# A change to a kernel

A Trainium2 kernel in raw Bass. Each change is traced through the code before it is run; then its result is given, and at the end why.

## The inputs

The reference program's inputs, by name, type and shape:

~~~text
x: float32 [4, 256, 256]
fside_BxSxS_0: float32 [4, 256, 256]
cond_512: float32 [4, 64]
L0_cond_w: float32 [256]
L0_cond_u: float32 [256]
L0_attn_w_qkv: float32 [256, 8192]
L0_attn_w_z: float32 [256, 4096]
L0_attn_w_b: float32 [256, 32]
L0_attn_w_a: float32 [256, 32]
L0_attn_conv_w: float32 [8192, 4]
L0_attn_dt_bias: float32 [32]
L0_attn_a_log: float32 [32]
L0_attn_norm_w: float32 [128]
L0_attn_w_out: float32 [4096, 256]
L0_cond2_w: float32 [256]
L0_cond2_u: float32 [256]
L0_ffn_gate_w: float32 [64, 256]
L0_ffn_gate_bias: float32 [64]
L0_ffn_w1: float32 [64, 64, 256]
L0_ffn_w2: float32 [64, 256, 64]
L0_ffn_shared_up: float32 [256, 256]
L0_ffn_shared_down: float32 [256, 256]
L1_cond_w: float32 [256]
L1_cond_u: float32 [256]
L1_attn_W_in: float32 [1024, 256]
L1_attn_conv_w: float32 [512, 512]
L1_attn_W_x: float32 [160, 512]
L1_attn_W_dt: float32 [512, 128]
L1_attn_b_dt: float32 [512]
L1_attn_D: float32 [512]
L1_attn_W_out: float32 [256, 512]
L1_cond2_w: float32 [256]
L1_cond2_u: float32 [256]
L1_ffn_w_router: float32 [256, 8]
L1_ffn_w_fc: float32 [8, 256, 256]
L1_ffn_w_proj: float32 [8, 256, 256]
~~~

## The kernel

This version passes the check below. Parts that the changes do not touch are left out, as marked.

~~~python
from contextlib import ExitStack
import math
import concourse.bass as bass
from concourse import mybir
# ... lines 5 to 11 stand in the diff
B, T, C = 4, 256, 256
CT = C // P
NT = B * T
TT = NT // P
HALF = 512
NH = NT // HALF
NGATES = 4
NKH, NVH, HD = 16, 32, 128
GK, GV = 2, 4
NG = NKH // GK
NF = 2 * GK + GV
KS = 4
PAIRS = GV * B
SB = 32
CAP = 30.0
# ... lines 27 to 29 left out
class Chain:
    def __init__(self, eng, sem, base=0):
        self.eng, self.sem, self.base, self.n = eng, sem, base, 0
    def __call__(self, ins):
        self.need(self.issue(ins))
    def issue(self, ins):
        self.n += 1
        ins.then_inc(self.sem, 1)
        return self.n
    def need(self, n):
        self.eng.wait_ge(self.sem, self.base + n)
def halves(h):
    return slice(h * HALF, (h + 1) * HALF)
def by_seq(ap, nb=B):
    return ap.rearrange("p (b t) -> p b t", b=nb)
def front_part(a, env, keep, room):
# ... lines 46 to 53 stand in the diff
        return room["pairs"][k].rearrange("p (c t) -> p c t", c=CT)
    f, fm, eu, ownv, sig, nf, df, nb, db = (pair(k) for k in range(9))
    ek, ekv = ([psum[:, 4 * c + at:4 * c + at + 2, :].rearrange("p h x -> p (h x)") for c in range(CT)] for at in (0, 2))
    taken = [0]
    def scratch(*shape):
        n = math.prod(shape)
        part = room["scratch"][:, taken[0]:taken[0] + n]
# ... lines 61 to 83 stand in the diff
        sp.dma_start(f[:, 1, :], a["fT"][P:2 * P, :]).then_inc(f_in[1], 16)
        sp.dma_start(xT[:], a["xT"].rearrange("(c p) n -> p c n", p=P)).then_inc(x_in, 16)
# ... lines 86 to 98 stand in the diff
        pool.memset(cols[:, 1:2], HD * 1e-12).then_inc(consts_set, 1)
        step = Chain(pool, pool_step)
        for c in range(CT):
# ... lines 102 to 105 left out
            step(pool.tensor_tensor(ownv[:, c, :], eu[:, c, :], f[:, c, :], ALU.mult))
            if c == 1:
# ... lines 108 to 127 stand in the diff
        act.preload_act_table_set("natural_log_exp_and_others")
        def into_bank(c):
            act.wait_ge(least_ready, 2 * c + 1)
            act.activation(ek[c], fm[:, c, :], ACT.Exp).then_inc(exps_ready, 1)
        def into_own(c):
            act.activation(fm[:, c, :], fm[:, c, :], ACT.Exp)
            act.wait_ge(least_ready, 2 * c + 2)
            act.activation(eu[:, c, :], eu[:, c, :], ACT.Exp).then_inc(exps_ready, 1)
        act.wait_ge(wu_in, 16)
        act.activation(ew, wu[:, 0:2, :].rearrange("p g c -> p (g c)"), ACT.Exp).then_inc(decay_exps, 1)
        act.wait_ge(decay_exps, 1)
        act.activation(dw, ew, ACT.Exp, scale=-1.0).then_inc(decay_exps, 1)
        into_bank(0)
        act.wait_ge(tsum_ready, 1)
        act.activation(es, tsum, ACT.Exp, scale=-1.0).then_inc(decay_exps, 1)
# ... lines 143 to 149 stand in the diff
        act.wait_ge(sig_ready, 1)
        act.wait_ge(tout_ready, 1)
        for b in range(B):
            part = sig[:, :, b * T:(b + 1) * T]
            act.activation(part, part, ACT.Copy, scale=tout[:, b:b + 1]).then_inc(sig_ready, 1)
# ... lines 155 to 160 left out
    def gains(act):
# ... lines 162 to 166 left out
        act.activation(beta[:], beta[:], ACT.Exp, scale=-1.0).then_inc(beta_step, 1)
    def soft(act):
        act.wait_ge(soft_step, 2)
        act.activation(e, mag, ACT.Exp, scale=-1.0).then_inc(soft_ready, 1)
        act.wait_ge(soft_ready, 1)
        act.activation(l, e, ACT.Ln, bias=1.0).then_inc(soft_ready, 1)
    def take_rows(act):
        act.wait_ge(sums_full, 1)
# ... lines 175 to 181 stand in the diff
            dve.tensor_scalar(fm[:, c, :], f[:, c, :], CAP, None, ALU.min).then_inc(least_ready, 1)
        def least_own(c):
            dve.tensor_scalar(eu[:, c, :], f[:, c, :], wu[:, NGATES, c:c + 1], CAP, ALU.add, ALU.min).then_inc(least_ready, 1)
# ... lines 185 to 232 left out
        scan(1, nf, ekv, 1).then_inc(fwd_ready, 1)
# ... lines 234 to 236 left out
        step.issue(scan(1, nb, ekv, -1))
        denominator(1)
# ... lines 239 to 245 stand in the diff
        dve.scalar_tensor_tensor(mag, pre, -1.0, pre, ALU.mult, ALU.max).then_inc(soft_step, 1)
    def middle(dve):
        step = Chain(dve, soft_step, 2)
# ... lines 249 to 286 stand in the diff
BLOCKS = 12
SLICE_STEPS = 13
# ... lines 289 to 296 stand in the diff
    wf = sb("wf", [P, CT, NF, P])
    wz = env["wz"]
    wo = sb("wo", [P, GV, C])
# ... lines 300 to 306 stand in the diff
    lk, u2, iu = (sb(n, [P, GK, TT]) for n in ("ln_k2", "u2", "inv_u"))
    z = sb("z", [P, GV, TT, HD])
# ... lines 309 to 315 stand in the diff
    mt = sb("mt", [P, SB, SB])
    xp = mt[:].rearrange("p (v k) c -> p v k c", v=GV)
    inv = rs[:].rearrange("p n x -> p (n x)")[:, 0:SB * SB].rearrange("p (i c) -> p i c", i=SB)
    t64 = sb("t64", [P, PAIRS * 2, 2 * SB])
# ... lines 320 to 346 stand in the diff
    def load_features(sp, p):
        sp.dma_start(wf[:], a["wf"][ds(p, 1), :, :, :, :].rearrange("o p c f n -> (o p) c f n")).then_inc(wf_in, 16)
    front = front_part(a, env, keep, dict(
# ... lines 350 to 356 stand in the diff
        slot = n - SHARED_TAPS
        return zs[:, slot // NH, halves(slot % NH)]
# ... lines 359 to 364 left out
    def groups(eng, group):
        for g in range(NG):
            group(g, g == 0, g == NG - 1)
    def sync(sp):
        def load_slice(k):
            c, s = slice_of(k)
# ... lines 371 to 391 stand in the diff
        sp.wait_ge(gate_full, NG * NU)
        sp.wait_ge(gram_full, NG * GK * B)
        sp.wait_ge(qsq_ready, NG * 4)
    def values_read(sp):
        sp.wait_ge(z_ready, NG * NU)
        sp.wait_ge(gate_out, 16 * NG)
    def tensor(pe):
# ... lines 399 to 420 left out
        def rms(g, n):
# ... lines 422 to 432 left out
        def gram(g, n):
            kh, s = n // B, n % B
            b0, b1 = (2, 3) if n % 2 == 0 else (0, 1)
            qk = feat[:, 2 * kh:2 * kh + 2, :]
            t0, t1 = s * T, s * T + P
# ... lines 438 to 458 stand in the diff
            for t in range(4):
                last = pe.transpose(banks[b][:, t * P:(t + 1) * P], conv[:, n, t * P:(t + 1) * P], ident[:])
            last.then_inc(turn_full, 1)
        def gate(g, n):
# ... lines 463 to 474 left out
        def merge32(v):
            for k in range(TT):
                n, at = v * TT + k, slice(k * SB, (k + 1) * SB)
                for q in (0, 64):
                    r = slice(q + SB, q + 2 * SB)
                    last = pe.matmul(banks[2 + v][q:q + SB, at], xp[r, v, k, :], invT[r, n, :], start=True, stop=True,
                                     skip_group_check=True)
# ... lines 482 to 496 left out
        def cross(v):
# ... lines 498 to 501 left out
        def mix(g, n):
# ... lines 503 to 510 left out
            last.then_inc(mix_full, 1)
        def group(g, first, last_group):
            p = g + 1
            before = g * NU
            EV = g * EVICTS
            pe.wait_ge(feat_ready, g * NF * NH + HF)
# ... lines 517 to 540 stand in the diff
                    if n == 5:
                        pe.wait_ge(og_ready, before)
                    output(g - 1, (n - 1) // 4, 4 + (n - 1) // 4, (n - 1) % 4)
                elif n + 1 < NU:
                    if HF + n <= SHARED_TAPS:
                        pe.wait_ge(conv_ready, HF + n)
                    else:
                        pe.wait_ge(tapped, 2 * (HF + n))
# ... lines 549 to 556 stand in the diff
            for n in range(NU):
                if n == 0:
                    pe.wait_ge(m_ready, (g + 1) * PAIRS)
# ... lines 560 to 575 left out
            def filler(n, c):
                if last_group:
                    return
# ... lines 579 to 587 stand in the diff
            pe.wait_ge(tr_ready, g * TURNS + 1)
            for v in range(GV):
# ... lines 590 to 594 left out
            pe.wait_ge(tr_ready, g * TURNS + 2)
# ... lines 596 to 687 left out
    def scalar(act):
        def own_tap(p, n):
# ... lines 690 to 692 left out
            act.activation(conv[:, n % HF, :], banks[bank_of(p, n)][:], ACT.Copy,
                           scale=taps[:, ORDER[n // NH], KS - 1:KS]).then_inc(conv0_ready, 1)
# ... lines 695 to 714 left out
        def square_q(g, first):
            if not first:
                act.wait_ge(sum_ready, g * NU)
            for kh in range(GK):
                for h in range(NH):
                    act.activation(qsq[:, kh, halves(h)], feat[:, 2 * kh, halves(h)], ACT.Square,
                                   scale=KQ ** 0.5).then_inc(qsq_ready, 1)
        def decays(g, first, n):
# ... lines 723 to 734 stand in the diff
            for q in range(4):
                r = slice(q * SB, (q + 1) * SB)
                to = blocks[r, :, :].rearrange("p (v t) i -> p v t i", v=GV)
                of = by_tile[r, :, :, 2 * P + q * SB:2 * P + (q + 1) * SB].rearrange("p (v s) t i -> p v (s t) i", v=GV)
                act.activation(to[:, 2 * kh:2 * kh + 2, t0:t1, :], of[:, 2 * kh:2 * kh + 2, t0:t1, :],
                               ACT.Copy).then_inc(blocks_ready, 1)
        def root(g, first, n):
# ... lines 742 to 747 left out
            act.wait_ge(ln_done, g * NU + n + 1)
            act.activation(rs[:, n % 3, :], rs[:, n % 3, :], ACT.Exp, scale=-0.5).then_inc(rs_ready, 1)
        def take_v(g, n):
            v, h = n // NH, n % NH
            act.wait_ge(turn_full, g * NU + n + 1)
            for t in range(4):
                tt = 4 * h + t
                last = act.activation(z[:, v, tt, :], banks[2 + n % 4][:, t * P:(t + 1) * P], ACT.Copy,
# ... lines 756 to 768 stand in the diff
                if not last_group:
                    own_tap(p, n)
# ... lines 771 to 777 stand in the diff
                    own_and_last(HF + n + 1)
# ... lines 779 to 900 left out
    def vector(dve):
# ... lines 902 to 916 left out
        def convolve_two(n):
            acc, src = by_seq(conv[:, n % HF, :], 2), by_seq(banks[bank_of(0, n)][:], 2)
            dve.wait_ge(conv0_ready, n + 1)
            for k in (1, 2):
                if k > 1:
                    dve.wait_ge(tapped, 2 * n + k - 1)
                dve.scalar_tensor_tensor(acc[:, :, k:], src[:, :, 0:T - k], taps[:, ORDER[n // NH], KS - 1 - k:KS - k],
                                         acc[:, :, k:], ALU.mult, ALU.add).then_inc(tapped, 1)
        def add_output(g, u, b):
            c, h = u // NH, u % NH
            dve.wait_ge(out_full, g * 4 + u + 1)
            dve.tensor_tensor(xT[:, c, halves(h)], xT[:, c, halves(h)], banks[b][:], ALU.add).then_inc(out_added, 1)
        def take_heads(p):
# ... lines 930 to 936 stand in the diff
            dve.tensor_tensor(ccol[:].rearrange("p (k r) t -> p k r t", k=GK),
                              bcol[:].rearrange("p (k r) t -> p k r t", k=GK),
                              u2[:].unsqueeze(2).to_broadcast([P, GK, 2, TT]), ALU.mult).then_inc(heads_done, 1)
        def normalize(g, n):
            dve.wait_ge(rs_ready, g * NU + n + 1)
            r = rs[:, n % 3, :]
            dve.scalar_tensor_tensor(r, banks[2 + n % 4][:], norm_w[:, 0:1], r, ALU.mult, ALU.mult).then_inc(og_ready, 1)
        def slice_part(k, u):
            c, b = k // B, k % B
            ekv, num, den, back = spare
            f, ek, own = gb[:, 0, :], gb[:, 1, :], gb[:, 2, :]
            dec = fac[:, 1, c, b:b + 1].to_broadcast([P, T])
            step = Chain(dve, slice_step, k * SLICE_STEPS)
            step.n = (0, 0, 3, 4, 5, 6, 8, 9, 10, 11, 13)[u]
            if u == 0:
                dve.wait_ge(slice_in, 16 * (k + 1))
# ... lines 953 to 961 stand in the diff
            elif u == 2:
                step(dve.tensor_tensor_scan(den, dec, ek, 0.0, ALU.mult, ALU.add))
            elif u == 3:
                step(dve.tensor_tensor_scan(num, dec, ekv, 0.0, ALU.mult, ALU.add))
            elif u == 4:
                step(dve.tensor_tensor_scan(back[:, ::-1], dec, ek[:, ::-1], 0.0, ALU.mult, ALU.add))
            elif u == 5:
# ... lines 969 to 986 stand in the diff
                take_taps(p)
            dve.wait_ge(heads_done, g * 2 + 2)
            if not first:
                normalize(g - 1, 7)
            for n in range(GK * B):
                kh, s = n // B, n % B
# ... lines 993 to 999 stand in the diff
                                             banks[b0][:].rearrange("p (a i) -> p a i", a=2),
                                             ccol[:, v, 2 * s:2 * s + 1],
                                             d[:, 0:T].unsqueeze(1).to_broadcast([P, 2, T]), ALU.mult, ALU.mult)
# ... lines 1003 to 1014 left out
            if not first:
                add_output(g - 1, 0, 4)
# ... lines 1017 to 1023 stand in the diff
                n = rows.stop - rows.start
                t = tmp[:, room:room + n * (j + 1)].rearrange("p (i c) -> p i c", i=n)
                return t, dve.tensor_tensor(t, mt[:, j, rows].unsqueeze(2).to_broadcast([P, n, j + 1]),
                                            inv[:, j, 0:j + 1].unsqueeze(1).to_broadcast([P, n, j + 1]), ALU.mult)
            for j in range(SB - 1):
# ... lines 1029 to 1034 left out
                t0, ins = outer(j, upper, 0)
                ins.then_inc(inv_step, 1)
                if j < SB - 2:
                    if j > 0:
                        dve.wait_ge(inv_step, done + 4 * j)
                    t1, ins = outer(j, lower, SB * SB // 2)
# ... lines 1041 to 1116 left out
    def gpsimd(pool):
        pool.memset(t64[:], 0.0).then_inc(zeroed, 1)
        front["gpsimd"](pool)
        def add(g, n):
            pool.wait_ge(sq_ready, g * NU + n + 1)
            out = sq[:, n % 3, :]
            pool.tensor_tensor(out, out, qsq[:, n // 4, halves(n % NH)], ALU.add).then_inc(sum_ready, 1)
        def multiply(g, n):
            out = zs[:, n // NH, halves(n % NH)]
            pool.wait_ge(og_ready, g * NU + n + 1)
            pool.tensor_tensor(out, out, rs[:, n % 3, :], ALU.mult).then_inc(gated, 1)
        def add_tap(n):
            pool.wait_ge(tapped, 2 * (n + 1))
# ... lines 1130 to 1148 stand in the diff
            pool.sem_inc(pool_passed, 1)
            for q in range(2):
                r = slice(q * SB, (q + 1) * SB)
                pool.tensor_copy(t64[r, :, r], invU[r, :, :]).then_inc(t64_set, 1)
            pool.wait_ge(tr_ready, (g + 1) * TURNS)
# ... lines 1154 to 1157 left out
            pool.wait_ge(qsq_ready, (g + 1) * 4)
            for n in range(NU):
# ... lines 1160 to 1167 stand in the diff
                features_read=features_read, values_read=values_read)
def border(env, number, name, gate, sig, opened):
    xT, rT, x_added = env["xT"], env["rT"], env["x_added"]
    sig_ready, r_ready = env["sem"](name + "sig_ready"), env["sem"](name + "r_ready")
# ... lines 1172 to 1193 left out
def late_gates(nc, ctx, a, env, named):
    def sb(n, shape, dt=F32):
        return ctx.enter_context(nc.sbuf_tensor("late_" + n, shape, dt))
    G = 2
# ... lines 1198 to 1200 left out
    wu, cond = sb("wu", [P, 2 * NGATES, CT]), sb("cond", [P, B, 64])
    tsum, tf, tout, thalf = (sb(n, [P, B]) for n in ("tsum", "tf", "tout", "thalf"))
# ... lines 1203 to 1206 left out
    ekv, own, ownv = sb("ekv", [P, T]), sb("own", [P, G, T]), sb("ownv", [P, G, T])
# ... lines 1208 to 1230 left out
        step = Chain(dve, step_done)
# ... lines 1232 to 1241 left out
    def part(dve, k, u):
        step = Chain(dve, step_done, BEFORE_SLICES + k * SLICE_STEPS)
        step.n = (0, 2, 2, 4, 5, 6, 10, 11)[u]
# ... lines 1245 to 1256 left out
        elif u in (3, 4):
            to_num, to_den, way = ((nf, df, 1), (nb, db, -1))[u - 3]
            for g in range(G):
                dec = now[:, g:g + 1].to_broadcast([P, T])
# ... lines 1261 to 1277 left out
def moe_phase(nc, ctx, a, env, which, prior):
    sem, banks, rT, ident = (env[k] for k in ("sem", "banks", "rT", "ident"))
    name = f"ffn{which}_"
    E, TOP = ((64, 6), (8, 2))[which]
# ... lines 1282 to 1285 left out
    def sb(n, shape, dt=F32):
        return ctx.enter_context(nc.sbuf_tensor(name + n, shape, dt))
# ... lines 1288 to 1300 left out
    gate = side[:, CT * NT:].rearrange("p (c n) -> p c n", c=CT) if which == 0 else env["gates"][:, 1, :, :]
    chunk = env["feat"][:].rearrange("p n x -> p (n x)").rearrange("p (s k n) -> p s k n", s=SLOTS, k=4)
    small = env["wz"][:].rearrange("p c v n -> p (c v n)")
    rw, bias = small[:, 0:CT * E].rearrange("p (c e) -> p c e", c=CT), small[:, CT * E:CT * E + E]
# ... lines 1305 to 1309 left out
    masked, marked = sb("masked", [P, TT, E + pad]), sb("marked", [P, TT, E + pad])
# ... lines 1311 to 1318 left out
    small_in, chunk_done = (named(n) for n in ("small_in", "chunk_done"))
# ... lines 1320 to 1350 left out
    def sync(sp, ahead_of=None):
# ... lines 1352 to 1399 left out
        def units(c, j, first=0):
# ... lines 1401 to 1434 left out
        step = Chain(dve, dve_step)
# ... lines 1436 to 1468 left out
        for tt in range(TT):
# ... lines 1470 to 1476 left out
        for tt in range(TT):
# ... lines 1478 to 1517 left out
    def tensor(pe):
# ... lines 1519 to 1537 left out
        def turn(four, j, ahead=True, opens=False, ends=False):
# ... lines 1539 to 1581 left out
def mixer_phase(nc, ctx, a, env):
    sem, banks, rT = (env[k] for k in ("sem", "banks", "rT"))
    NI = 4
    def sb(n, shape, dt=F32):
        return ctx.enter_context(nc.sbuf_tensor("mixer_" + n, shape, dt))
# ... lines 1587 to 1591 left out
    NU = NI * NH
# ... lines 1593 to 1654 left out
def layers_kernel(nc, a, out):
    with ExitStack() as ctx:
        def sem(name):
            return ctx.enter_context(nc.semaphore(name))
        def sb(name, shape, dt=F32):
            return ctx.enter_context(nc.sbuf_tensor(name, shape, dt))
        env = dict(sem=sem)
        env["psum"] = ctx.enter_context(nc.psum_tensor("bank", [P, 8, 512], F32))
        env["banks"] = [env["psum"][:, i, :] for i in range(8)]
        env["xT"], env["rT"] = sb("xT", [P, CT, NT]), sb("rT", [P, CT, NT])
        env["ident"], env["ones"], env["cols"] = sb("ident", [P, P]), sb("ones", [P, P]), sb("cols", [P, 2])
        env["gate_dram"] = nc.dram_tensor("gate_dram", (P, CT, NT), F32).ap()
        env["consts_in"], env["consts_set"] = sem("consts_in"), sem("consts_set")
        env["wz"] = sb("wz", [P, CT, GV, P])
        env["conv"], env["feat"] = sb("conv", [P, HF, HALF]), sb("feat", [P, 2 * GK, NT])
        env["x_added"] = sem("x_added")
        phase_end, out_done = sem("phase_end"), sem("out_done")
# ... lines 1672 to 1679 stand in the diff
        env["gates"] = sb("gates", [P, 2, CT, NT])
        env["mixer"] = {n: sb("mixer_" + n, shape) for n, shape in (
# ... lines 1682 to 1748 left out
def laid_out(inputs):
# ... lines 1750 to 1761 left out
        first = w1.reshape(CT, P, -1, 2 * P).transpose(2, 1, 0, 3)
        return np.concatenate([first, w2.reshape(-1, 2, P, C).transpose(0, 2, 1, 3)], 2)
    def spread(experts, width, n, parts, first=0):
# ... lines 1765 to 1769 left out
    d = {
# ... lines 1771 to 1791 left out
        "ident": np.eye(P, dtype=f4), "eye3": np.tile(np.eye(NVH, dtype=f4), (3, 1)),
# ... lines 1793 to 1810 left out
~~~

## The check

Each version is built for the chip and then run in the instruction-level simulator with its race detector on. The run must end, and the outputs must be finite and agree with the reference within bounds. A version can fail by a data race, a semaphore race, a deadlock, NaN or inf, wrong values, a read of memory that it has not written, or a refusal by the build. The simulator fills memory that was never written with NaN and refuses most reads of bytes that still belong to an earlier tile.

## Change 1, to the kernel above

~~~diff
--- before.py
+++ after.py
@@ -5,7 +5,6 @@
 ALU = mybir.AluOpType
 ACT = mybir.ActivationFunctionType
 F32 = mybir.dt.float32
-BF16 = mybir.dt.bfloat16
 AX_X = mybir.AxisListType.X
 ds = bass.ds
 P = 128
@@ -46,8 +45,7 @@
     sem, xT, rT, ones, cols, ident = (env[k] for k in ("sem", "xT", "rT", "ones", "cols", "ident"))
     banks, psum = env["banks"], env["psum"]
     consts_in, consts_set = env["consts_in"], env["consts_set"]
-    beta, neg_g, rows, eye3, mask, identb, wu, tout, fac = (
-        keep[k] for k in ("beta", "neg_g", "rows", "eye3", "mask", "identb", "wu", "tout", "fac"))
+    beta, neg_g, mask, wu, tout, fac = (keep[k] for k in ("beta", "neg_g", "mask", "wu", "tout", "fac"))
     taps_all, norm_w, load_features = room["taps_all"], room["norm_w"], room["load_features"]
     small_in = room["small_in"]
     def pair(k):
@@ -61,23 +59,22 @@
         taken[0] += n
         names = "abc"[:len(shape)]
         return part.rearrange(f"p ({' '.join(names)}) -> p {' '.join(names)}", **dict(zip(names, shape)))
-    wba, cum, g3 = scratch(CT, 2 * NVH), scratch(2, P), scratch(TT, 3, NVH)
-    dtb, alog, ga, mask32 = scratch(NVH), scratch(NVH), scratch(NVH), scratch(P)
+    wba, cum = scratch(CT, 2 * NVH), scratch(2, P)
+    dtb, alog, ga = scratch(NVH), scratch(NVH), scratch(NVH)
     pre, mag, e, l, sp_, g = (scratch(TT, NVH) for _ in range(6))
-    grow = scratch(NT)[0:96, :]
+    grow = scratch(NT)[0:NVH, :]
     cond = room["cond"][:, 0:B * 64].rearrange("p (b t) -> p b t", b=B)
     tsum, es, tf, thalf, ew, dw = (room["small"][:, k * 4:k * 4 + 4] for k in range(6))
     f_in = [sem(f"f_in{c}") for c in range(CT)]
-    wu_in, cond_in, x_in, heads_in, decay_in = (sem(n) for n in ("wu_in", "cond_in", "x_in", "heads_in", "decay_in"))
+    wu_in, cond_in, x_in, heads_in = (sem(n) for n in ("wu_in", "cond_in", "x_in", "heads_in"))
     least_ready, exps_ready, tsum_ready, decay_exps, tout_ready, sig_ready = (
         sem(n) for n in ("least_ready", "exps_ready", "tsum_ready", "decay_exps", "tout_ready", "sig_ready"))
     fwd_ready, own_added, den_ready, rec_ready, r_ready = (
         sem(n) for n in ("fwd_ready", "own_added", "den_ready", "rec_ready", "r_ready"))
-    ba_full, beta_step, soft_step, soft_ready, sums_full, sums_read, rows_step = (
-        sem(n) for n in ("ba_full", "beta_step", "soft_step", "soft_ready", "sums_full", "sums_read", "rows_step"))
+    ba_full, beta_step, soft_step, soft_ready, sums_full, sums_read, rows_out = (
+        sem(n) for n in ("ba_full", "beta_step", "soft_step", "soft_ready", "sums_full", "sums_read", "rows_out"))
     dve_step, pool_step = sem("front_dve_step"), sem("front_pool_step")
     COLS_READ, ROWS_READ, SUM_BANKS = 1, 3, (5, 7)
-    COPIED, ROW_STEPS = 2, 6
     ba = banks[4].rearrange("p (t n) -> p t n", t=TT)
     def sync(sp):
         sp.dma_start(f[:, 0, :], a["fT"][0:P, :]).then_inc(f_in[0], 16)
@@ -86,13 +83,18 @@
         sp.dma_start(wba, a["wba"].rearrange("(c p) n -> p c n", p=P)).then_inc(heads_in, 16)
         sp.dma_start(dtb, a["dt_bias"].partition_broadcast(P)).then_inc(heads_in, 16)
         sp.dma_start(alog, a["a_log"].partition_broadcast(P)).then_inc(heads_in, 16)
+        sp.dma_start(cum, a["cum"]).then_inc(heads_in, 16)
+        sp.dma_start(mask[:], a["mask"]).then_inc(heads_in, 16)
         load_features(sp, 0)
         sp.dma_start(taps_all[:], a["taps"]).then_inc(small_in, 16)
-        sp.dma_start(cum, a["cum"]).then_inc(decay_in, 16)
-        sp.dma_start(mask32, a["mask"]).then_inc(decay_in, 16)
-        sp.dma_start(eye3[:], a["eye3"]).then_inc(decay_in, 16)
         sp.dma_start(ident[:], a["ident"]).then_inc(consts_in, 16)
         sp.dma_start(norm_w[:], a["norm_w"].rearrange("(p o) -> p o", o=1)).then_inc(small_in, 16)
+    def store_rows(sp):
+        by_tile = grow.rearrange("h (s r t) -> h s r t", s=B, r=2)
+        sp.wait_ge(sums_read, ROWS_READ)
+        sp.dma_start(room["rows_dram"][:, :, 0:2, :], by_tile).then_inc(rows_out, 16)
+        sp.dma_start(room["rows_dram"][:, :, 2, :], by_tile[:, :, 1, :]).then_inc(rows_out, 16)
+        sp.wait_ge(rows_out, 32)
     def gpsimd(pool):
         pool.memset(ones[:], 1.0).then_inc(consts_set, 1)
         pool.memset(cols[:, 0:1], 1e-6).then_inc(consts_set, 1)
@@ -108,20 +110,6 @@
                 pool.wait_ge(r_ready, 1)
             pool.wait_ge(fwd_ready, 2 * c + 2)
             pool.tensor_tensor(nf[:, c, :], nf[:, c, :], ownv[:, c, :], ALU.add).then_inc(own_added, 1)
-        rest = Chain(pool, rows_step)
-        pool.wait_ge(decay_in, 48)
-        pool.wait_ge(consts_in, 16)
-        rest.issue(pool.tensor_copy(mask[:], mask32))
-        rest.issue(pool.tensor_copy(identb[:], ident[:]))
-        for h in range(NH):
-            at = halves(h)
-            pool.wait_ge(sums_read, COLS_READ + h + 1)
-            rest(pool.tensor_copy(rows[:, at], grow[:, at]))
-            rest(pool.tensor_tensor(grow[:, at], grow[:, at], rows[:, at], ALU.subtract))
-            rest.issue(pool.tensor_copy(rows[32:64, at], grow[32:64, at]))
-            rest(pool.tensor_copy(rows[64:96, at], grow[64:96, at]))
-            rest(pool.tensor_tensor(grow[64:96, at], grow[64:96, at], rows[64:96, at], ALU.subtract))
-            rest(pool.tensor_copy(rows[64:96, at], grow[64:96, at]))
     def scalar(act):
         act.dma_start(wu[:], a["wu"]).then_inc(wu_in, 16)
         act.dma_start(cond, a["cond"].partition_broadcast(P)).then_inc(cond_in, 16)
@@ -143,7 +131,7 @@
         into_own(0)
         into_bank(1)
         into_own(1)
-        act.wait_ge(heads_in, 48)
+        act.wait_ge(heads_in, 80)
         act.activation(ga, alog, ACT.Exp).then_inc(decay_exps, 1)
         act.wait_ge(x_in, 16)
         act.activation(sig[:], xT[:], ACT.Sigmoid).then_inc(sig_ready, 1)
@@ -175,7 +163,7 @@
         act.mul(neg_g[:], banks[4][:, 0:TT * NVH].rearrange("p (t n) -> p t n", t=TT), -1.0).then_inc(sums_read, 1)
         act.wait_ge(sums_full, 2)
         for h in range(NH):
-            act.activation(grow[:, halves(h)], banks[SUM_BANKS[h]][0:96, :], ACT.Copy).then_inc(sums_read, 1)
+            act.activation(grow[:, halves(h)], banks[SUM_BANKS[h]][0:NVH, :], ACT.Copy).then_inc(sums_read, 1)
     def vector(dve):
         step = Chain(dve, dve_step)
         def least(c):
@@ -239,7 +227,7 @@
         numerator(1)
         quotient(1)
     def early(dve):
-        dve.wait_ge(heads_in, 48)
+        dve.wait_ge(heads_in, 80)
         dve.wait_ge(beta_step, 1)
         dve.tensor_tensor(pre, ba[:, :, NVH:], dtb.unsqueeze(1).to_broadcast([P, TT, NVH]), ALU.add).then_inc(soft_step, 1)
         dve.wait_ge(soft_step, 1)
@@ -249,38 +237,37 @@
         dve.wait_ge(soft_ready, 2)
         step(dve.scalar_tensor_tensor(sp_, pre, 0.0, l, ALU.max, ALU.add))
         dve.wait_ge(decay_exps, 4)
-        step(dve.scalar_tensor_tensor(g, sp_, -1.0, ga.unsqueeze(1).to_broadcast([P, TT, NVH]), ALU.mult, ALU.mult))
-        step.issue(dve.tensor_copy(g3, g.unsqueeze(2).to_broadcast([P, TT, 3, NVH])))
+        step.issue(dve.scalar_tensor_tensor(g, sp_, -1.0, ga.unsqueeze(1).to_broadcast([P, TT, NVH]),
+                                            ALU.mult, ALU.mult))
     def heads_full(pe, c):
         if c == 0:
-            pe.wait_ge(heads_in, 48)
+            pe.wait_ge(heads_in, 80)
         for tt in range(TT):
             last = pe.matmul(ba[:, tt, :], rT[:, c, tt * P:(tt + 1) * P], wba[:, c, :],
                              start=(c == 0 and tt == 0), stop=(c == CT - 1), skip_group_check=True)
         if c == CT - 1:
             last.then_inc(ba_full, 1)
     def sums(pe):
-        pe.wait_ge(soft_step, 5)
-        pe.wait_ge(decay_in, 48)
+        pe.wait_ge(soft_step, 4)
         pe.wait_ge(beta_step, 3)
         for tt in range(TT):
             last = pe.matmul(banks[4][:, tt * NVH:(tt + 1) * NVH], cum[:, tt % 2, :], g[:, tt, :],
                              start=True, stop=True)
         last.then_inc(sums_full, 1)
         for tt in range(TT):
-            last = pe.matmul(banks[SUM_BANKS[tt // 4]][0:96, tt % 4 * P:(tt % 4 + 1) * P],
-                             g3[:, tt, :, :].rearrange("p a h -> p (a h)"), cum[:, tt % 2, :],
+            last = pe.matmul(banks[SUM_BANKS[tt // 4]][0:NVH, tt % 4 * P:(tt % 4 + 1) * P],
+                             g[:, tt, :], cum[:, tt % 2, :],
                              start=True, stop=True)
         last.then_inc(sums_full, 1)
     return dict(sync=sync, gpsimd=gpsimd, scalar=scalar, gains=gains, soft=soft, take_rows=take_rows, vector=vector,
                 early=early, middle=middle, heads_full=heads_full, sums=sums, r_ready=r_ready, sums_read=sums_read,
-                rows_step=rows_step, COLS_READ=COLS_READ, ROWS_READ=ROWS_READ,
-                ROWS_READY=[COPIED + ROW_STEPS * (h + 1) for h in range(NH)])
+                store_rows=store_rows, heads_in=heads_in, rows_out=rows_out, COLS_READ=COLS_READ, ROWS_READ=ROWS_READ)
 HF = 2 * GK * NH
 ORDER = [2 * kh + 1 for kh in range(GK)] + [2 * kh for kh in range(GK)] + list(range(2 * GK, NF))
 NU = GV * NH
 KQ = HD * HD * 1e-6
 SHARED_TAPS = HF + 2
+OWN_DEC = 2
 EVICTS = 20
 STAGES = 16
 TURNS = 2
@@ -289,8 +276,7 @@
 def delta_phase(nc, ctx, a, env, keep):
     sem, banks, xT, rT, ones, cols = (env[k] for k in ("sem", "banks", "xT", "rT", "ones", "cols"))
     EPS, EPSQ = cols[:, 0:1], cols[:, 1:2]
-    beta, neg_g, rows, eye3, mask, identb, wu, tout, fac = (
-        keep[k] for k in ("beta", "neg_g", "rows", "eye3", "mask", "identb", "wu", "tout", "fac"))
+    beta, neg_g, mask, wu, tout, fac = (keep[k] for k in ("beta", "neg_g", "mask", "wu", "tout", "fac"))
     ident = env["ident"]
     def sb(name, shape, dt=F32):
         return ctx.enter_context(nc.sbuf_tensor(name, shape, dt))
@@ -300,7 +286,6 @@
     taps_all, taps = sb("taps_all", [P, NG, NF, KS]), sb("taps", [P, NF, KS])
     norm_w = sb("norm_w", [P, 1])
     conv, feat = env["conv"], env["feat"]
-    sel = sb("sel", [96, GV, P], BF16)
     gcol, bcol, ccol = (sb(n, [P, GV, TT]) for n in ("gcol", "bcol", "ccol"))
     sq, rs = sb("sq", [P, 3, HALF]), sb("rs", [P, 3, HALF])
     qsq = sb("qsq", [P, GK, NT])
@@ -309,7 +294,11 @@
     m = sb("m", [P, PAIRS, 6 * P])
     by_tile = m[:].rearrange("p n (t x) -> p n t x", t=2)
     tmp = sb("tmp", [P, SB * SB])
-    dec = [t[:, r * 3 * P:(r + 1) * 3 * P] for t in (tmp[:], qsq[:].rearrange("p k x -> p (k x)")) for r in range(2)]
+    own_dec = sb("decays", [P, OWN_DEC, 3 * P])
+    dec = [own_dec[:, r, :] for r in range(OWN_DEC)] + [
+        t[:, r * 3 * P:(r + 1) * 3 * P] for t in (tmp[:], qsq[:].rearrange("p k x -> p (k x)")) for r in range(2)]
+    ND = len(dec)
+    rows_dram = nc.dram_tensor("decay_rows", (NVH, B, 3, P), F32).ap()
     ksq = tmp[:].rearrange("p (h x) -> p h x", h=NH)
     blocks = sq[:].rearrange("p n x -> p (n x)")[:, 0:SB * SB].rearrange("p (n i) -> p n i", n=PAIRS * 2)
     invT, invU = blocks, tmp[:].rearrange("p (n c) -> p n c", n=PAIRS * 2)
@@ -320,27 +309,29 @@
     pT = sb("pT", [P, PAIRS * 2, P])
     zs = sb("zs", [P, GV, NT])
     wf_in, wz_in, wo_in, small_in = (sem(n) for n in ("wf_in", "wz_in", "wo_in", "small_in"))
-    proj_full, turn_full, gram_full, decay_full, gate_full, stage_full, cross_full, mix_full, rms_full, knorm_full, \
+    proj_full, turn_full, gram_full, gate_full, stage_full, cross_full, mix_full, rms_full, knorm_full, \
         out_full = (sem(n + "_full") for n in (
-            "proj", "turn", "gram", "decay", "gate", "stage", "cross", "mix", "rms", "knorm", "out"))
+            "proj", "turn", "gram", "gate", "stage", "cross", "mix", "rms", "knorm", "out"))
     conv0_ready, feat_ready, qsq_ready, ksq_ready, lk_done, u_ready, dec_ready, zs_ready, z_ready, evicted, sq_ready, \
         ln_done, rs_ready = (sem(n) for n in (
             "conv0_ready", "feat_ready", "qsq_ready", "ksq_ready", "lk_done", "u_ready", "dec_ready", "zs_ready",
             "z_ready", "evicted", "sq_ready", "ln_done", "rs_ready"))
-    taps_ready, tapped, conv_ready, sel_ready, heads_done, m_ready, mt_ready, inv_step, tr_ready, crossed, og_ready, \
+    taps_ready, tapped, conv_ready, masked, heads_done, m_ready, mt_ready, inv_step, tr_ready, crossed, og_ready, \
         out_added = (sem(n) for n in (
-            "taps_ready", "tapped", "conv_ready", "sel_ready", "heads_done", "m_ready", "mt_ready", "inv_step",
+            "taps_ready", "tapped", "conv_ready", "masked", "heads_done", "m_ready", "mt_ready", "inv_step",
             "tr_ready", "crossed", "og_ready", "out_added"))
-    zeroed, inv_zero, inv_set, sum_ready, gated = (
-        sem(n) for n in ("zeroed", "inv_zero", "inv_set", "sum_ready", "gated"))
+    zeroed, inv_set, sum_ready, gated = (
+        sem(n) for n in ("zeroed", "inv_set", "sum_ready", "gated"))
     y_full, x_full, q_ready, x_ready = (sem(n) for n in ("y_full", "x_full", "q_ready", "x_ready"))
     blocks_ready, t64_set, placed = sem("blocks_ready"), sem("t64_set"), sem("placed")
     pe_passed, pool_passed = sem("pe_passed"), sem("pool_passed")
+    dec_in = [sem(f"dec_in{b}") for b in range(ND)]
     INV_STEPS = 4 * (SB - 2) + 2
     gb, small = sb("slice", [P, 3, T]), sb("front_small", [P, 24])
-    slice_in, slice_mu, slice_exp, slice_step, slice_den, slice_rec, slice_done, gate_out = (
-        sem(n) for n in ("slice_in", "slice_mu", "slice_exp", "slice_step", "slice_den", "slice_rec",
-                         "slice_done", "gate_out"))
+    slice_in, slice_mark, slice_act, slice_step, gate_out = (
+        sem(n) for n in ("slice_in", "slice_mark", "slice_act", "slice_step", "gate_out"))
+    MU, DEN, DONE = 1, 2, 3
+    EXP, LOG, REC = 1, 2, 3
     flat_m, flat_z, flat_zs, flat_mt = (m[:].rearrange("p n x -> p (n x)"), z[:].rearrange("p v t d -> p (v t d)"),
                                         zs[:].rearrange("p v t -> p (v t)"), mt[:].rearrange("p i c -> p (i c)"))
     spare = [flat_mt[:, i * T:(i + 1) * T] for i in range(4)]
@@ -350,7 +341,11 @@
         pairs=[flat_m[:, k * 2 * NT:(k + 1) * 2 * NT] for k in range(5)] +
               [flat_z[:, 0:2 * NT], flat_z[:, 2 * NT:], flat_zs[:, 0:2 * NT], flat_zs[:, 2 * NT:]],
         scratch=pT[:].rearrange("p n x -> p (n x)"), cond=flat_mt, small=small,
-        taps_all=taps_all, norm_w=norm_w, load_features=load_features, small_in=small_in))
+        taps_all=taps_all, norm_w=norm_w, load_features=load_features, small_in=small_in,
+        rows_dram=rows_dram))
+    def uses(g, i):
+        b = i % ND
+        return g * len(range(b, PAIRS, ND)) + i // ND + 1
     def slice_of(k):
         return k // B, slice(k % B * T, (k % B + 1) * T)
     def last_tap(n):
@@ -371,21 +366,50 @@
             sp.dma_start(gb[:, 0, :], a["fT"][c * P:(c + 1) * P, s]).then_inc(slice_in, 16)
         def store_slice(k):
             c, s = slice_of(k)
-            sp.wait_ge(slice_done, k + 1)
+            sp.wait_ge(slice_mark, 3 * k + DONE)
             sp.dma_start(env["gate_dram"][:, c, s], gb[:, 1, :]).then_inc(gate_out, 16)
+        def load_decay(g, i):
+            v, s = 2 * (i // 2 // B) + i % 2, i // 2 % B
+            sp.dma_start(dec[i % ND], rows_dram[g * GV + v, s, :, :].rearrange("r t -> (r t)").partition_broadcast(P))\
+              .then_inc(dec_in[i % ND], 16)
+        def load_first(g, own):
+            if own:
+                sp.wait_ge(m_ready, g * PAIRS)
+                for i in range(OWN_DEC):
+                    load_decay(g, i)
+                return
+            sp.wait_ge(knorm_full, (g + 1) * GK)
+            for i in range(OWN_DEC, OWN_DEC + 2):
+                load_decay(g, i)
+            if g:
+                sp.wait_ge(sum_ready, g * NU)
+            for i in range(OWN_DEC + 2, ND):
+                load_decay(g, i)
         def group(g, first, last):
-            sp.wait_ge(sel_ready, g + 1)
+            sp.wait_ge(heads_done, g * 2 + 1)
             sp.dma_start(wz[:], a["wz"][ds(g, 1), :, :, :, :].rearrange("o p c f n -> (o p) c f n")).then_inc(wz_in, 16)
             if not first:
                 store_slice(g - 1)
                 load_slice(g)
-            if not last:
+            load_first(g, False)
+            if not first and not last:
                 sp.wait_ge(conv0_ready, (g + 1) * NF * NH)
                 load_features(sp, g + 1)
+            for i in range(ND, PAIRS):
+                sp.wait_ge(m_ready, g * PAIRS + i - ND + 1)
+                load_decay(g, i)
+            if first:
+                sp.wait_ge(conv0_ready, NF * NH)
+                load_features(sp, 1)
+            if not last:
+                load_first(g + 1, True)
             sp.wait_ge(tr_ready, g * TURNS + 2)
             sp.dma_start(wo[:], a["wo"][ds(g, 1), :, :, :].rearrange("o p v n -> (o p) v n")).then_inc(wo_in, 16)
         front["sync"](sp)
         load_slice(0)
+        front["store_rows"](sp)
+        for i in range(OWN_DEC):
+            load_decay(0, i)
         groups(sp, group)
         store_slice(NG - 1)
     def features_read(sp):
@@ -438,21 +462,6 @@
             pe.matmul(banks[b0][:], feat[:, 2 * kh + 1, t0:t1], qk[:, :, t0:t0 + T], start=True, stop=True)
             pe.matmul(banks[b1][:, 0:2 * P], feat[:, 2 * kh + 1, t1:t1 + P], qk[:, :, t1:t1 + P],
                       start=True, stop=True).then_inc(gram_full, 1)
-        def decay(g, n):
-            kh, s = n // B, n % B
-            t0, t1 = s * T, s * T + P
-            for r in range(2):
-                i = 2 * n + r
-                if i >= 2:
-                    pe.wait_ge(dec_ready, g * PAIRS + i - 1)
-                e = banks[6 + r]
-                pe.matmul(e[:, 0:T], sel[:, 2 * kh + r, :], rows[:, t0:t0 + T], start=True, stop=False,
-                          skip_group_check=True)
-                pe.matmul(e[:, T:T + P], sel[:, 2 * kh + r, :], rows[:, t1:t1 + P], start=False, stop=False,
-                          skip_group_check=True)
-                pe.matmul(e[:, 0:P], identb[:], mask[:], start=False, stop=False, skip_group_check=True)
-                pe.matmul(e[:, T:T + P], identb[:], mask[:], start=False, stop=True,
-                          skip_group_check=True).then_inc(decay_full, 1)
         def turn_v(g, n):
             pe.wait_ge(feat_ready, g * NF * NH + HF + n + 1)
             b = 2 + n % 4
@@ -517,24 +526,13 @@
             if not first:
                 pe.wait_ge(og_ready, before - 2)
             gram(g, 0)
-            pe.wait_ge(sel_ready, g + 1)
-            if first:
-                pe.wait_ge(front["rows_step"], front["ROWS_READY"][0])
-                pe.wait_ge(lk_done, 2)
-            else:
-                pe.wait_ge(ln_done, before)
-            decay(g, 0)
             if not first:
                 pe.wait_ge(conv_ready, (g + 1) * NF * NH)
             gram(g, 1)
-            decay(g, 1)
             for n in range(1, GK * B):
                 if n >= 2:
                     pe.wait_ge(m_ready, g * PAIRS + 2 * n - 2)
                     gram(g, n)
-                    if first and n == 2:
-                        pe.wait_ge(front["rows_step"], front["ROWS_READY"][1])
-                    decay(g, n)
                 if not first:
                     if n == 1:
                         pe.wait_ge(og_ready, before - 1)
@@ -549,8 +547,8 @@
                     project(0, HF + n + 1)
             if not first:
                 output(g - 1, 1, 5, 3)
+                pe.wait_ge(ln_done, before)
                 for u in (2, 3):
-                    pe.wait_ge(dec_ready, g * PAIRS + 13 + u)
                     for v in range(GV):
                         output(g - 1, u, 4 + u, v)
             pe.wait_ge(wz_in, (g + 1) * 16)
@@ -579,9 +577,7 @@
                 if c == 0:
                     if n >= 4:
                         pe.wait_ge(conv_ready, p * NF * NH + n - 3)
-                    elif first:
-                        pe.wait_ge(dec_ready, PAIRS)
-                    else:
+                    elif not first:
                         pe.wait_ge(out_added, g * 4 + n - 3)
                 half(p, n, c)
             filler(2, 0)
@@ -723,12 +719,10 @@
             for r in range(2):
                 i = 2 * n + r
                 v, s = 2 * (n // B) + r, n % B
-                if i >= 4:
-                    act.wait_ge(m_ready, g * PAIRS + i - 3)
-                act.wait_ge(decay_full, g * PAIRS + i + 1)
-                act.activation(dec[i % 4][:, 0:T], banks[6 + r][:, 0:T], ACT.Exp, bias=gcol[:, v, 2 * s:2 * s + 1])
-                act.activation(dec[i % 4][:, T:], banks[6 + r][:, T:T + P], ACT.Exp,
-                               bias=gcol[:, v, 2 * s + 1:2 * s + 2]).then_inc(dec_ready, 1)
+                e = dec[i % ND]
+                act.wait_ge(masked, g * PAIRS + i + 1)
+                act.activation(e[:, 0:T], e[:, 0:T], ACT.Exp, bias=gcol[:, v, 2 * s:2 * s + 1])
+                act.activation(e[:, T:], e[:, T:], ACT.Exp, bias=gcol[:, v, 2 * s + 1:2 * s + 2]).then_inc(dec_ready, 1)
         def take_blocks(g, kh, seqs, after):
             act.wait_ge(m_ready, g * PAIRS + after)
             t0, t1 = 2 * seqs[0], 2 * seqs[-1] + 2
@@ -756,13 +750,13 @@
                                       scale=iu[:, v // 2, tt:tt + 1])
             last.then_inc(z_ready, 1)
         def slice_exp_of(k):
-            act.wait_ge(slice_mu, k + 1)
-            act.activation(gb[:, 1:3, :], gb[:, 1:3, :], ACT.Exp).then_inc(slice_exp, 1)
+            act.wait_ge(slice_mark, 3 * k + MU)
+            act.activation(gb[:, 1:3, :], gb[:, 1:3, :], ACT.Exp).then_inc(slice_act, 1)
         def slice_rec_of(k):
-            act.wait_ge(slice_den, k + 1)
-            act.activation(gb[:, 2, :], spare[2], ACT.Ln).then_inc(slice_rec, 1)
-            act.wait_ge(slice_rec, 2 * k + 1)
-            act.activation(gb[:, 2, :], gb[:, 2, :], ACT.Exp, scale=-1.0).then_inc(slice_rec, 1)
+            act.wait_ge(slice_mark, 3 * k + DEN)
+            act.activation(gb[:, 2, :], spare[2], ACT.Ln).then_inc(slice_act, 1)
+            act.wait_ge(slice_act, 3 * k + LOG)
+            act.activation(gb[:, 2, :], gb[:, 2, :], ACT.Exp, scale=-1.0).then_inc(slice_act, 1)
         def group(g, first, last_group):
             p = g + 1
             def take_tap(n):
@@ -771,7 +765,7 @@
             def take_silu(n):
                 if not last_group:
                     silu(p, n)
-            act.wait_ge(sel_ready, g + 1)
+            act.wait_ge(heads_done, g * 2 + 1)
             for n in range(GK * B):
                 decays(g, first, n)
                 if first and 1 <= n < NU - 1:
@@ -930,7 +924,6 @@
             hs = ds(p * GV, GV)
             dve.tensor_copy(gcol[:], neg_g[:, :, hs].rearrange("p t h -> p h t"))
             dve.tensor_copy(bcol[:], beta[:, :, hs].rearrange("p t h -> p h t")).then_inc(heads_done, 1)
-            dve.tensor_copy(sel[:], eye3[:, hs].unsqueeze(2).to_broadcast([96, GV, P])).then_inc(sel_ready, 1)
         def scale_heads(p):
             dve.wait_ge(u_ready, (p + 1) * GK)
             dve.wait_ge(heads_done, p * 2 + 1)
@@ -953,9 +946,9 @@
                 if k:
                     dve.wait_ge(gate_out, 16 * k)
                 dve.tensor_scalar(ek, f, CAP, None, ALU.min)
-                dve.tensor_scalar(own, f, wu[:, NGATES + 1, c:c + 1], CAP, ALU.add, ALU.min).then_inc(slice_mu, 1)
+                dve.tensor_scalar(own, f, wu[:, NGATES + 1, c:c + 1], CAP, ALU.add, ALU.min).then_inc(slice_mark, 1)
             elif u == 1:
-                dve.wait_ge(slice_exp, k + 1)
+                dve.wait_ge(slice_act, 3 * k + EXP)
                 step.issue(dve.tensor_tensor(ekv, ek, f, ALU.mult))
                 step(dve.tensor_tensor(own, own, ek, ALU.subtract))
                 step(dve.tensor_tensor(f, own, f, ALU.mult))
@@ -969,18 +962,18 @@
                 step(dve.tensor_tensor(den, den, back, ALU.add))
                 step(dve.tensor_tensor(den, den, own, ALU.add))
             elif u == 6:
-                dve.tensor_scalar(den, den, 1e-8, None, ALU.max).then_inc(slice_den, 1)
+                dve.tensor_scalar(den, den, 1e-8, None, ALU.max).then_inc(slice_mark, 1)
                 step(dve.tensor_tensor_scan(back[:, ::-1], dec, ekv[:, ::-1], 0.0, ALU.mult, ALU.add))
             elif u == 7:
                 step(dve.tensor_tensor(num, num, back, ALU.add))
             elif u == 8:
                 step(dve.tensor_tensor(num, num, f, ALU.add))
             elif u == 9:
-                dve.wait_ge(slice_rec, 2 * k + 2)
+                dve.wait_ge(slice_act, 3 * k + REC)
                 step(dve.tensor_tensor(ekv, den, own, ALU.mult))
                 step(dve.scalar_tensor_tensor(ekv, ekv, 2.0, own, ALU.subtract, ALU.mult))
             else:
-                dve.scalar_tensor_tensor(ek, num, tout[:, b:b + 1], ekv, ALU.mult, ALU.mult).then_inc(slice_done, 1)
+                dve.scalar_tensor_tensor(ek, num, tout[:, b:b + 1], ekv, ALU.mult, ALU.mult).then_inc(slice_mark, 1)
         def group(g, first, last_group):
             p = g + 1
             if not last_group and not first:
@@ -993,7 +986,7 @@
                 b0, b1 = (2, 3) if n % 2 == 0 else (0, 1)
                 dve.wait_ge(gram_full, g * GK * B + n + 1)
                 for r in range(2):
-                    v, d = 2 * kh + r, dec[(2 * n + r) % 4]
+                    v, d = 2 * kh + r, dec[(2 * n + r) % ND]
                     dve.wait_ge(dec_ready, g * PAIRS + 2 * n + r + 1)
                     to = m[:, v * B + s, :]
                     dve.scalar_tensor_tensor(to[:, 0:2 * T].rearrange("p (a i) -> p a i", a=2),
@@ -1017,7 +1010,7 @@
                 add_output(g - 1, 1, 5)
             dve.wait_ge(blocks_ready, (g + 1) * BLOCKS)
             dve.transpose(mt[:].rearrange("p j i -> p i j"), blocks.rearrange("p n i -> p i n")).then_inc(mt_ready, 1)
-            dve.wait_ge(inv_set, g + 1)
+            dve.wait_ge(inv_set, 2 * g + 2)
             dve.wait_ge(mt_ready, g + 1)
             done = g * INV_STEPS
             def outer(j, rows, room):
@@ -1130,19 +1123,33 @@
             acc = by_seq(conv[:, n % HF, :], 2)
             pool.tensor_tensor(acc[:, :, KS - 1:], acc[:, :, KS - 1:], by_seq(last_tap(n), 2)[:, :, KS - 1:],
                                ALU.add).then_inc(conv_ready, 1)
+        def hide(g, i):
+            pool.wait_ge(dec_in[i % ND], 16 * uses(g, i))
+            ends = dec[i % ND].rearrange("p (r t) -> p r t", r=3)[:, 0::2, :]
+            pool.tensor_tensor(ends, ends, mask[:].unsqueeze(1).to_broadcast([P, 2, P]), ALU.add).then_inc(masked, 1)
         def group(g, first):
             if not first:
                 pool.wait_ge(gated, g * NU)
                 pool.wait_ge(tr_ready, g * TURNS)
                 pool.sem_inc(pool_passed, 1)
-            pool.memset(inv, 0.0).then_inc(inv_zero, 1)
-            pool.wait_ge(inv_zero, g + 1)
+            pool.memset(inv, 0.0).then_inc(inv_set, 1)
+            pool.wait_ge(inv_set, 2 * g + 1)
             pool.sem_inc(pool_passed, 1)
             pool.memset(inv.rearrange("p i c -> p (i c)")[:, ::SB + 1], 1.0).then_inc(inv_set, 1)
             if first:
-                pool.wait_ge(sel_ready, 1)
+                pool.wait_ge(heads_done, 1)
+                pool.wait_ge(front["rows_out"], 32)
                 pool.memset(pT[:], 0.0).then_inc(zeroed, 1)
-                for n in range(SHARED_TAPS, NF * NH):
+                pool.wait_ge(front["heads_in"], 80)
+                for i in range(ND):
+                    hide(0, i)
+            for i in range(ND, PAIRS):
+                hide(g, i)
+                n = SHARED_TAPS + (i - ND) // 2
+                if first and (i - ND) % 2 and n < NF * NH:
+                    add_tap(n)
+            if first:
+                for n in range(SHARED_TAPS + (PAIRS - ND) // 2, NF * NH):
                     add_tap(n)
             pool.wait_ge(tr_ready, g * TURNS + 1)
             pool.wait_ge(zeroed, 2)
@@ -1160,8 +1167,13 @@
                 add(g, n)
                 if n >= 2:
                     multiply(g, n - 2)
+                if n >= 3 and g < NG - 1 and n - 3 < OWN_DEC + 2:
+                    hide(g + 1, n - 3)
             for n in (NU - 2, NU - 1):
                 multiply(g, n)
+            if g < NG - 1:
+                for i in range(OWN_DEC + 2, ND):
+                    hide(g + 1, i)
         for g in range(NG):
             group(g, g == 0)
     return dict(sync=sync, tensor=tensor, scalar=scalar, vector=vector, gpsimd=gpsimd, last_sum=last_sum,
@@ -1672,8 +1684,7 @@
         parts = []
         with ExitStack() as kept:
             keep = {n: kept.enter_context(nc.sbuf_tensor(n, shape, dt)) for n, shape, dt in (
-                ("beta", [P, TT, NVH], F32), ("neg_g", [P, TT, NVH], F32), ("rows", [96, NT], BF16),
-                ("eye3", [96, NVH], F32), ("mask", [P, P], BF16), ("identb", [P, P], BF16),
+                ("beta", [P, TT, NVH], F32), ("neg_g", [P, TT, NVH], F32), ("mask", [P, P], F32),
                 ("wu", [P, 2 * NGATES, CT], F32), ("tout", [P, B], F32), ("fac", [P, 2, CT, B], F32))}
             with ExitStack() as mem:
                 parts.append(delta_phase(nc, mem, a, env, keep))
~~~

### Trace

**Step 1. Hunks in order.**
- BF16 goes. `rows`, `eye3`, `identb` leave `keep`; `mask` becomes F32.
- Front: `g3` and `mask32` go, and `grow` has 32 partitions. `decay_in` and `rows_step` go and `rows_out` comes. `cum` and `mask` load on `heads_in`, now 80.
- `store_rows` writes DRAM `decay_rows`; the Pool row-splitting chain goes.
- `middle` and `sums`: `soft_step` threshold 5 becomes 4, and banks 5 and 7 get 32 rows.
- `delta_phase`: `sel` goes, and `own_dec` makes `dec` six slots (2 own, 2 in `tmp`, 2 in `qsq`). Semaphores `masked`, `dec_in[6]`, `slice_mark` and `slice_act` come.
- sync: `load_decay`, `load_first`, a later `load_features(1)`.
- tensor: `decay` goes, the `ln_done` wait moves, and `dec_ready`, `lk_done` and `rows_step` waits go.
- scalar: Exp in place on `dec[i % ND]` after `masked`.
- vector: `% ND`, merged slice semaphores, `inv_set` at 2g+2.
- gpsimd: `hide`, interleaved with taps and adds.

**Step 2. Front counts.** `heads_in` receives wba, dtb, alog, cum and mask: 5*16 = 80. The printed waits in scalar, `early` and `heads_full` say 80, and Pool waits 80 before `hide` reads mask. `soft_step`: pre 1, mag 2, sp_ 3, g 4, and PE waits 4. `cum` is covered by PE's 80 at `heads_full(0)`.

**Step 3. DRAM rows.** `sums_read` reaches 3 after neg_g and two halves of `grow`. Then two DMAs bring `rows_out` to 32, and SP waits 32 before any `load_decay`. Shapes are (32,4,2,128) and (32,4,128). Slot layout: r=0 holds t 0..127, r=1 and r=2 hold 128..255. The old PE code put mask on `e[:, 0:P]` and `e[:, T:T+P]`, and `[:, 0::2, :]` names the same columns. Pair i=9: n=4, v=2*(4//4)+1=3, s=0, both in `load_decay` and in `decays`. The values therefore match, without the bf16 splitting.

**Step 4. Does `pool.memset(pT)` overwrite scratch still in use?** `grow`, `g` and `cum` lie in pT. `rows_out` 32 follows `sums_read` 3, which follows `sums_full` 2, so PE, ScalarE and both DMAs are through. Closed by `pool.wait_ge(front["rows_out"], 32)`.

**Step 5. Slot counts.** ND=6. Slots 0..3 have three uses per group and slots 4 and 5 two. `uses(1,0)`=3+0+1=4, and `uses(1,4)`=2+0+1=3. For i=6, SP waits `m_ready` g*16+1 (pair 0 consumed); for i=15, g*16+10 (pair 9). Each slot has its own semaphore, and its earlier load was waited on by Pool before the next is issued. That meets the Trainium skill's warning (DMA: Bandwidth & Descriptors) about two DMAs in flight sharing one semaphore. `masked` counts 16 per group in pair order, including the hides done one group early.

**Step 6. Aliased slots.** `tmp` slots: each `ksq` covers all 1024 words of `tmp`, so after `knorm_full` (g+1)*2 its readers are done and earlier users precede it. Slots 2 and 3 end at 768 words. `qsq` slots: for g>0 the wait is `sum_ready` g*8, the last of Pool's adds that read qsq; for g=0 no `room` entry uses qsq. Own slots: `m_ready` (g+1)*16. The last qsq use is now pair 11, earlier than the old pair 15; the last tmp use is pair 15, and the DVE inverse that writes tmp next follows DVE's own reads.

**Step 7. Group 0 circular waits.** After hide 7 Pool does `add_tap(10)`, which needs `tapped` 22. PE waits `tapped` 22 at n=3, before gram(4), so DVE must already issue `convolve_two(10)` before pair 8. Middle: `add_tap(12)` after hide 11 needs 26, which PE requires before gram(6), pair 12. `add_tap(13)` after hide 13 needs 28, required before gram(7). `add_tap(14)` follows hide 15 and 15 comes in the tail: 10..15 are each done once. SP defers `load_features(1)` behind the decay loads, so `conv0_ready` 16 cannot block pairs 6..15. No cycle arises here.

**Step 8. Later groups, the tighter question.** Inside the add loop Pool runs `hide(g+1, 2)` after `add(g,5)` and before `add(g,6)`. It needs SP to pass `tr_ready`, `heads_done` 2(g+1)+1, `slice_mark` 3g+3 and `knorm_full` 2(g+2). If DVE reached the end of slice g or `take_heads(g+1)` only after `normalize(g,6)`, there would be a cycle, since that needs `sum_ready` of add 6. The printed code puts `normalize(g-1, 7)` at the next group's head, after the heads wait. The order of the other calls stands in lines 1041 to 1116, which are left out. No cycle follows from printed lines. Slots 4 and 5 are hidden after `multiply(7)`; their load needs `sum_ready` (g+1)*8, already given.

**Step 9. PE's removed waits.** Banks 6 and 7 no longer carry decays. `ln_done` now precedes outputs u=2,3, the first visible writers of banks 6 and 7; gram(1) uses 0 and 1, outputs 0 and 1 use 4 and 5. The `dec_ready` PAIRS wait before the first halves is implied by the earlier `m_ready` (g+1)*16. `lk_done` 2 is implied through `m_ready`, because ScalarE reads lk before `decays`. For front banks 5 and 7, `ROWS_READ` is still exported; its use is not printed. The old Pool chain also carried `consts_in` to PE, whose transposes read `ident`; whether PE has its own wait is in left-out lines.

**Step 10. Merged semaphores.** `slice_mark`: u=0, 6, 10 give 3k+1, 3k+2, 3k+3, all from DVE. `slice_act`: Exp, Ln, Exp give 3k+1..3. `inv_set`: Pool's memsets give 2g+1 and 2g+2, and DVE waits 2g+2. `heads_done` 2g+1 rises on the bcol copy, which follows the gcol copy on VectorE's strict FIFO queue.

**Step 11. Space and legality.** Per partition: +3072 (own_dec), +256 (mask), −1024 (sel), −2048 (rows), −128 (eye3), −256 (identb) = −128 bytes. Semaphores: ten go and ten come. `hide` is an SBUF-only fp32 add on GpSimd, with no PSUM operand. ScalarE's in-place Exp is elementwise on the same range.

**Step 12. Weighing.** No printed line yields a fault. The riskiest new access is the DMA into `tmp` slots 2 and 3, closed by `sp.wait_ge(knorm_full, (g + 1) * GK)`. What remains open is the Pool order of step 8 (a hang) and the ident wait of step 9 (a race), neither shown by the text. The forecast is that the version passes.

Verdict before the run: it passes the check (chance of passing: 71 in 100).

### Result

The version passed the check.

## Why change 1 passed

A near version deadlocked:

~~~text
DeadlockException: Deadlock detected!
simulate(): machine quiescent with 35 timeline(s) still parked — deadlock:
  core 0 I-13792: parked on SemWait { wait: SyncWait { sync_type: semaphore, id: 157, ant_name: Some("dec_in0"), wait_mode: sem_ge_imm, wait_value: Some(32), wait_reg: None }, receive_overhead_ns: 35 }
  core 0 I-6567: parked on SemWait { wait: SyncWait { sync_type: semaphore, id: 135, ant_name: Some("masked"), wait_mode: sem_ge_imm, wait_value: Some(7), wait_reg: None }, receive_overhead_ns: 8 }
[cut]
~~~

From that version to this one:

~~~diff
--- before.py
+++ after.py
@@ -393,5 +393,5 @@
                 load_slice(g)
             load_first(g, False)
-            if not last:
+            if not first and not last:
                 sp.wait_ge(conv0_ready, (g + 1) * NF * NH)
                 load_features(sp, g + 1)
@@ -399,4 +399,7 @@
                 sp.wait_ge(m_ready, g * PAIRS + i - ND + 1)
                 load_decay(g, i)
+            if first:
+                sp.wait_ge(conv0_ready, NF * NH)
+                load_features(sp, 1)
             if not last:
                 load_first(g + 1, True)
~~~

The place most easily broken is SP's in-order stream in group 0, which now both reloads decay slots and prefetches `wf`. `load_features(sp, 1)` must wait for `conv0_ready` of `NF * NH` = 16. In group 0 ScalarE interleaves `own_and_last(HF + n + 1)` with `decays`; tap 15, which brings `conv0_ready` to 16, comes at n=6, behind pairs 12 and 13. Those pairs need reloaded slots.

The near version waited for 16 before the loop `for i in range(ND, PAIRS)`. Pair 6, the second use of slot 0, was never loaded. The message fits: one instruction is parked on `dec_in0` at 32, as `hide(0, 6)` is (`uses(0, 6)` = 2), and another on `masked` at 7, as `decays` at n=3 is. Likely the third side is SP on `conv0_ready`; the cut message does not print it. SP waits for ScalarE, ScalarE for Pool, Pool for SP.

Here `if not first and not last:` skips the early wait, and `if first:` places it after pair 15's load. Each reload then needs only `m_ready` g*16 + i − 5, which pairs already loaded can supply. The deciding rule comes from the code: an engine's waits are met in program order, so no wait may stand ahead of a load that its own fulfilment needs.

The trace in hindsight. The forecast was right. Step 7 decided it: "SP defers `load_features(1)` behind the decay loads, so `conv0_ready` 16 cannot block pairs 6..15". The near run confirms that this order matters, though the step did not trace ScalarE's tap order behind it. Recounted: slots 0 to 3 have three uses and 4 and 5 two; space is −128 bytes; ten semaphores go and ten come. The doubts of step 8 (Pool order against the left-out vector lines) and step 9 (PE's wait for `ident`) are settled for the simulator by the pass; no chip run is shown. Step 9's remark that ScalarE reads lk before `decays` rests on left-out lines.

To carry over. When loads that feed a pipeline join an in-order queue that also holds a prefetch, check whether the prefetch's wait can be met before those loads are issued, in the first group separately, where other engines interleave their work differently.
